# A change to a kernel

A Trainium2 kernel in Tile for eight cores. Each change is traced through the code before it is run; then its result is given, and at the end why.

## The inputs

From the reference program:

~~~python
kernel_name = 'mk_seq_preln_d1_jaxref_r4_6d8ef3'
~~~

The reference program's inputs, by name, type and shape, before any split over the cores:

~~~text
L0_attn_x: bfloat16 [8, 512, 512]
L0_attn_Wq: bfloat16 [512, 512]
L0_attn_Wk: bfloat16 [128, 512]
L0_attn_Wv: bfloat16 [128, 512]
L0_attn_memory: bfloat16 [128, 128]
L0_attn_memory_norm: bfloat16 [128, 1]
L0_attn_memory_weight: bfloat16 [1]
L0_ffn_router_w: bfloat16 [16, 512]
L0_ffn_e_bias: bfloat16 [16]
L0_ffn_gate_up_proj: bfloat16 [16, 384, 512]
L0_ffn_down_proj: bfloat16 [16, 512, 192]
L0_ffn_shared_gate_w: bfloat16 [192, 512]
L0_ffn_shared_up_w: bfloat16 [192, 512]
L0_ffn_shared_down_w: bfloat16 [512, 192]
~~~

## The kernel

This version passes the check below. Lines that stand in the diff are not repeated here, as marked.

~~~python
from concourse import bass, mybir
from concourse.masks import make_identity
BF = mybir.dt.bfloat16
F32 = mybir.dt.float32
U32 = mybir.dt.uint32
# ... lines 6 to 11 stand in the diff
def input_shard_spec():
    ax = ("core_a", "core_b", "hbm")
    return {
        "L0_attn_x": (ax, None, None),
        "L0_ffn_gate_up_proj": (ax, None, None),
        "L0_ffn_down_proj": (ax, None, None),
    }
def kernel(tc, ins, outs):
    nc = tc.nc
    out = outs[0]
# ... lines 22 to 56 stand in the diff
            de = dwn[e].rearrange("(b p) i -> p b i", p=128)
            nc.sync.dma_start(out=Dn[:, e], in_=de[:, :, 0:128])
            nc.sync.dma_start(out=Dt[:, :, 64 * e:64 * e + 64], in_=de[:, :, 128:192])
# ... lines 60 to 101 stand in the diff
        ve = cp.tile([128, NST], F32, name="ve")
# ... lines 103 to 233 stand in the diff
                for i in range(2):
                    q = 2 * hf + i
                    V.scalar_tensor_tensor(out=xa[:, 128 * q:128 * (q + 1)], in0=ps[:, i, 0:128],
# ... lines 237 to 276 stand in the diff
            m2 = wp.tile([128, 2], F32, name="m2")
            V.bn_aggr(out=m2[:], in_=bs[:])
            v2 = wp.tile([128, 1], F32, name="v2")
# ... lines 280 to 301 stand in the diff
            S.activation(out=th[:], in_=lg[:], func=ACT.Tanh, scale=0.5)
            sc = wp.tile([128, 16], F32, name="sc")
            V.tensor_scalar(out=sc[:], in0=th[:], scalar1=0.5, scalar2=0.5, op0=ALU.mult, op1=ALU.add)
            sel = wp.tile([128, 16], F32, name="sel")
            V.tensor_tensor(out=sel[:], in0=sc[:], in1=eb32[:], op=ALU.add)
            mx = wp.tile([128, 8], F32, name="mx")
            ix = wp.tile([128, 8], U32, name="ix")
            V.max_with_indices(out_max=mx[:], out_indices=ix[:], in_=sel[:])
            ixf = wp.tile([128, 4, 1], F32, name="ixf")
            V.tensor_copy(out=ixf[:, :, 0], in_=ix[:, 0:4])
            eq = wp.tile([128, 4, 16], F32, name="eq")
            V.tensor_tensor(out=eq[:], in0=iota[:], in1=ixf[:].to_broadcast([128, 4, 16]), op=ALU.is_equal)
            mk = wp.tile([128, 16], F32, name="mk")
            V.tensor_reduce(out=mk[:], in_=eq[:].rearrange("p a b -> p b a"), axis=AX.X, op=ALU.add)
            cm = wp.tile([128, 16], F32, name="cm")
            sm = wp.tile([128, 1], F32, name="sm")
            V.scalar_tensor_tensor(out=cm[:], in0=mk[:], scalar=1.0, in1=sc[:], op0=ALU.mult, op1=ALU.mult,
                                   accum_out=sm[:])
# ... lines 320 to 331 stand in the diff
            scr = dp.tile([16, 128], BF, name=f"scr{st}")
            nc.sync.dma_start(out=scr[:, :], in_=cs[:])
            cb = wp.tile([128, 24, 128], BF, name="cb")
            nc.sync.dma_start(out=cb[:, 0:16, :], in_=scr[:, :].partition_broadcast(128))
# ... lines 336 to 347 stand in the diff
            tt_ = wp.tile([128, 2, 128], BF, name="tt", bufs=3)
            S.activation(out=tt_[:], in_=gu[:, :, 0, :], func=ACT.Tanh, scale=0.5)
            B = wp.tile([128, 2, 128], BF, name="B", bufs=3)
            ci = pairs[2 * b][1]
            if ci is None:
                V.tensor_scalar(out=B[:], in0=gu[:, :, 1, :], scalar1=0.5, scalar2=None, op0=ALU.mult)
            else:
                V.tensor_tensor(out=B[:], in0=gu[:, :, 1, :], in1=state[("cb", st)][:, ci:ci + 2, :], op=ALU.mult)
            A = wp.tile([128, 2, 128], BF, name="A", bufs=3)
            V.scalar_tensor_tensor(out=A[:], in0=tt_[:], scalar=1.0, in1=gu[:, :, 0, :], op0=ALU.add, op1=ALU.mult)
            h = wp.tile([128, 2, 128], BF, name="h", bufs=4)
            V.tensor_tensor(out=h[:], in0=A[:], in1=B[:], op=ALU.mult)
            state[("h", st, b)] = h
        def moe_dn(st, b):
            if b == 0:
                state[("y", st)] = pp.tile([128, 512], F32, name="y", tag="y")
            y = state[("y", st)]
            h = state.pop(("h", st, b))
            for i in range(2):
                w = pairs[2 * b + i][0]
# ... lines 368 to 412 stand in the diff
~~~

## The check

Each version is built for the chip and then run in the instruction-level simulator with its race detector on. The run must end, and the outputs must be finite and agree with the reference within bounds. A version can fail by a data race, a semaphore race, a deadlock, NaN or inf, wrong values, a read of memory that it has not written, or a refusal by the build. The simulator fills memory that was never written with NaN and refuses most reads of bytes that still belong to an earlier tile. Tile gives a tile its slot at its first write; tiles of one tag take their slots in the order in which the code first writes them, while other ready work may be reordered; a deadlock over slots is found when the kernel is built.

## Change 1, to the kernel above

~~~diff
--- before.py
+++ after.py
@@ -6,6 +6,7 @@
 ALU = mybir.AluOpType
 ACT = mybir.ActivationFunctionType
 AX = mybir.AxisListType
+ET = mybir.EngineType
 PSUM = bass.MemoryType.PSUM
 NST = 4
 EPS = 1e-5
@@ -22,35 +23,37 @@
     x = ins["L0_attn_x"]
     with (
         tc.tile_pool(name="const", bufs=1) as cp,
+        tc.tile_pool(name="work", bufs=2) as wp,
         tc.tile_pool(name="psum", bufs=1, space=PSUM) as pp,
         tc.tile_pool(name="dram", bufs=1, space=bass.MemoryType.DRAM) as dp,
     ):
-        _body(tc, nc, ins, out, x, cp, pp, dp)
-def _body(tc, nc, ins, out, x, cp, pp, dp):
+        _body(tc, nc, ins, out, x, cp, wp, pp, dp)
+def _body(tc, nc, ins, out, x, cp, wp, pp, dp):
     V, S, G, T = nc.vector, nc.scalar, nc.gpsimd, nc.tensor
     E = [cp.tile([128, 8, 1536], BF, name=f"E{j}") for j in range(3)]
-    outg = [dp.tile([8, 128, 512], BF, name=f"outg{s}") for s in range(NST)]
-    with tc.collective(
-        replica_groups=[list(range(8))],
-        shared_outs=[t[:] for t in E] + [t[:, :, :] for t in outg],
-        sems=3 + NST,
-    ) as cc:
-        startup = tc.tile_pool(name="startup", bufs=1)
-        sp = startup.__enter__()
-        wp = sp
+    outg = [dp.tile([8, 128, 512], BF, name=f"outg{s}") for s in range(NST - 1)]
+    outl = cp.tile([128, 8, 512], BF, name="outl")
+    with (
+        tc.collective(
+            replica_groups=[list(range(8))],
+            shared_outs=[t[:] for t in E] + [t[:, :, :] for t in outg] + [outl[:]],
+            sems=3 + NST,
+        ) as cc,
+        tc.manual_schedule(engines={ET.PE, ET.Activation, ET.DVE}),
+    ):
         xin = cp.tile([128, NST, 512], BF, name="xin")
         for st in range(NST):
             nc.sync.dma_start(out=xin[:, st, :], in_=x[0, st * 128:(st + 1) * 128, :])
-        wq = sp.tile([128, 4, 512], BF, name="wq")
-        nc.scalar.dma_start(out=wq[:], in_=ins["L0_attn_Wq"].rearrange("(q p) h -> p q h", p=128))
-        wkv = sp.tile([128, 2, 512], BF, name="wkv")
+        wkv = cp.tile([128, 2, 512], BF, name="wkv")
         nc.scalar.dma_start(out=wkv[:, 0, :], in_=ins["L0_attn_Wk"][:, :])
         nc.scalar.dma_start(out=wkv[:, 1, :], in_=ins["L0_attn_Wv"][:, :])
+        wq = cp.tile([128, 4, 512], BF, name="wq")
+        nc.scalar.dma_start(out=wq[:], in_=ins["L0_attn_Wq"].rearrange("(q p) h -> p q h", p=128))
         gup = ins["L0_ffn_gate_up_proj"]
         dwn = ins["L0_ffn_down_proj"]
-        GU = sp.tile([128, 6, 512], BF, name="GU")
-        Dn = sp.tile([128, 2, 4, 128], BF, name="Dn")
-        Dt = sp.tile([128, 4, 128], BF, name="Dt")
+        GU = cp.tile([128, 6, 512], BF, name="GU")
+        Dn = cp.tile([128, 2, 4, 128], BF, name="Dn")
+        Dt = cp.tile([128, 4, 128], BF, name="Dt")
         for e in range(2):
             ge = gup[e].rearrange("(a r) h -> r a h", a=2)
             nc.sync.dma_start(out=GU[:, 2 * e:2 * e + 2, :], in_=ge[0:128])
@@ -60,42 +63,65 @@
         for e in range(2):
             ge = gup[e].rearrange("(a r) h -> r a h", a=2)
             nc.sync.dma_start(out=GU[64 * e:64 * e + 64, 4:6, :], in_=ge[128:192])
+        dum = cp.tile([128, 1], F32, name="dum")
+        V.memset(dum[:], 0.0)
+        S.activation(out=dum[:], in_=dum[:], func=ACT.Exp)
+        ident = cp.tile([128, 128], BF, name="ident")
+        make_identity(nc, ident[:])
+        id32 = cp.tile([128, 128], F32, name="id32")
+        G.tensor_copy(out=id32[:], in_=ident[:])
+        mhalf = cp.tile([128, 4], F32, name="mhalf")
+        G.memset(mhalf[:], -0.5)
+        ones = cp.tile([128, 128], BF, name="ones")
+        V.memset(ones[:], 1.0)
+        on32 = cp.tile([128, 128], F32, name="on32")
+        V.memset(on32[:], 1.0)
+        wkT = cp.tile([128, 4, 2, 4, 2, 16], BF, name="wkT")
+        G.memset(wkT[:], 0.0)
+        vA = cp.tile([128, 4, 8, 17], BF, name="vA")
+        G.memset(vA[:, :, :, 16:17], 1.0)
+        mwb = cp.tile([128, 1], BF, name="mwb")
+        nc.scalar.dma_start(out=mwb[:], in_=ins["L0_attn_memory_weight"][:].partition_broadcast(128))
         memN = cp.tile([128, 129], BF, name="memN")
         nc.scalar.dma_start(out=memN[:, 0:128], in_=ins["L0_attn_memory"][:, :])
         nc.scalar.dma_start(out=memN[:, 128:129], in_=ins["L0_attn_memory_norm"][:, :])
-        mwb = cp.tile([128, 1], BF, name="mwb")
-        nc.scalar.dma_start(out=mwb[:], in_=ins["L0_attn_memory_weight"][:].partition_broadcast(128))
-        SG = sp.tile([128, 4, 512], BF, name="SG")
+        SG = cp.tile([128, 4, 512], BF, name="SG")
         G.memset(SG[64:128, 2:4, :], 0.0)
-        SD = sp.tile([128, 4, 256], BF, name="SD")
+        SD = cp.tile([128, 4, 256], BF, name="SD")
         G.memset(SD[:, :, 192:256], 0.0)
         for a, nm in ((0, "L0_ffn_shared_gate_w"), (1, "L0_ffn_shared_up_w")):
             nc.sync.dma_start(out=SG[:, a, :], in_=ins[nm][0:128, :])
             nc.sync.dma_start(out=SG[0:64, 2 + a, :], in_=ins[nm][128:192, :])
         nc.sync.dma_start(out=SD[:, :, 0:192], in_=ins["L0_ffn_shared_down_w"].rearrange("(b p) i -> p b i", p=128))
-        rw = sp.tile([128, 512], BF, name="rw")
+        rw = cp.tile([128, 512], BF, name="rw")
         G.memset(rw[:], 0.0)
-        nc.scalar.dma_start(out=rw[0:16, :], in_=ins["L0_ffn_router_w"][:, :])
+        nc.sync.dma_start(out=rw[0:16, :], in_=ins["L0_ffn_router_w"][:, :])
         ebb = cp.tile([128, 16], BF, name="ebb")
-        nc.scalar.dma_start(out=ebb[:], in_=ins["L0_ffn_e_bias"][:].partition_broadcast(128))
-        ident = cp.tile([128, 128], BF, name="ident")
-        make_identity(nc, ident[:])
-        mhalf = cp.tile([128, 4], F32, name="mhalf")
-        G.memset(mhalf[:], -0.5)
-        half = cp.tile([128, 128], BF, name="half")
-        G.memset(half[:], 0.5)
+        nc.sync.dma_start(out=ebb[:], in_=ins["L0_ffn_e_bias"][:].partition_broadcast(128))
         iota = cp.tile([128, 4, 16], F32, name="iota")
         G.iota(iota[:], pattern=[[0, 4], [1, 16]], base=0, channel_multiplier=0, allow_small_or_imprecise_dtypes=True)
-        eb32 = cp.tile([128, 16], F32, name="eb32")
-        V.tensor_copy(out=eb32[:], in_=ebb[:])
-        wt = cp.tile([128, 1], F32, name="wt")
-        S.activation(out=wt[:], in_=mwb[:], func=ACT.Tanh, scale=0.5)
-        wv = cp.tile([128, 1], F32, name="wv")
-        V.tensor_scalar(out=wv[:], in0=wt[:], scalar1=0.5, scalar2=0.5, op0=ALU.mult, op1=ALU.add)
-        w1m = cp.tile([128, 1], F32, name="w1m")
-        V.tensor_scalar(out=w1m[:], in0=wt[:], scalar1=-0.5, scalar2=0.5, op0=ALU.mult, op1=ALU.add)
+        TAGS = ["gu", "y", "gu", "S", "pv", "S"]
+        tpi = [0]
+        def tp_psum(tags):
+            tpi[0] += 1
+            tag = tags[tpi[0] % len(tags)]
+            return pp.tile([128, 4, 128], BF, name="tp", tag=tag, bufs=1 if tag in ("y", "pv") else 2)
+        def tp4(dst, srcs, eng, tags=TAGS):
+            ps = tp_psum(tags)
+            for i, s_ in enumerate(srcs):
+                T.transpose(ps[:, i, :], s_, ident[:])
+            if dst is None:
+                return ps
+            if eng is V:
+                V.tensor_copy(out=dst, in_=ps[:])
+            else:
+                S.copy(out=dst, in_=ps[:])
+        def blk(t, n=4):
+            return [t[:, 128 * k:128 * (k + 1)] for k in range(n)]
+        xT = cp.tile([128, 4, 512], BF, name="xT")
         mv = cp.tile([128, NST, 2], F32, name="mv")
         for st in range(NST):
+            tp4(xT[:, :, st * 128:(st + 1) * 128], blk(xin[:, st, :]), S)
             bs = wp.tile([128, 6], F32, name="bs")
             V.bn_stats(out=bs[:], in_=xin[:, st, :])
             V.bn_aggr(out=mv[:, st, :], in_=bs[:])
@@ -103,131 +129,99 @@
         V.tensor_scalar(out=ve[:], in0=mv[:, :, 1], scalar1=EPS, scalar2=None, op0=ALU.add)
         rs = cp.tile([128, NST], F32, name="rs")
         G.tensor_tensor(out=rs[:], in0=ve[:], in1=mhalf[:], op=ALU.pow)
-        xn32 = sp.tile([128, NST, 512], F32, name="xn32")
-        xnh = sp.tile([128, NST, 512], BF, name="xnh")
-        xnl = sp.tile([128, NST, 512], BF, name="xnl")
+        psk = tp4(None, blk(wkv[:, 0, :]), None)
+        for e in range(2):
+            V.tensor_copy(out=wkT[:, :, e, :, e, :],
+                          in_=psk[:].rearrange("p k (m e d) -> p k m e d", m=4, e=2)[:, :, :, e, :])
+        wvT = cp.tile([128, 4, 128], BF, name="wvT")
+        tp4(wvT[:], blk(wkv[:, 1, :]), S)
+        Dm = cp.tile([128, NST, 128], BF, name="Dm")
         for st in range(NST):
-            V.tensor_scalar(out=xnh[:, st, :], in0=xin[:, st, :], scalar1=mv[:, st, 0:1], scalar2=rs[:, st:st + 1],
-                            op0=ALU.subtract, op1=ALU.mult)
-        for st in range(NST):
-            V.tensor_scalar(out=xn32[:, st, :], in0=xin[:, st, :], scalar1=mv[:, st, 0:1], scalar2=rs[:, st:st + 1],
-                            op0=ALU.subtract, op1=ALU.mult)
-            G.tensor_tensor(out=xnl[:, st, :], in0=xn32[:, st, :], in1=xnh[:, st, :], op=ALU.subtract)
-        ring = [0]
-        TAGS = ["S", "gu", "S", "gu"]
-        def evac(dst, src):
-            ring[0] += 1
-            if ring[0] % 2:
-                V.tensor_copy(out=dst, in_=src)
-            else:
-                S.copy(out=dst, in_=src)
-        tpi = [0]
-        def tp4(dst, srcs):
-            tpi[0] += 1
-            tag = TAGS[tpi[0] % 4]
-            ps = pp.tile([128, 4, 128], BF, name="tp", tag=tag, bufs=2)
-            for i, s_ in enumerate(srcs):
-                T.transpose(ps[:, i, :], s_, ident[:])
-            evac(dst, ps[:])
-        def blk(t, n=4):
-            return [t[:, 128 * k:128 * (k + 1)] for k in range(n)]
+            V.tensor_scalar(out=Dm[:, st, :], in0=ident[:], scalar1=mv[:, st, 0:1], scalar2=None, op0=ALU.mult)
         wqT = cp.tile([128, 4, 4, 128], BF, name="wqT")
         for q in range(4):
-            tp4(wqT[:, q], blk(wq[:, q, :]))
-        wkT = cp.tile([128, 2, 4, 8, 16], BF, name="wkT")
-        G.memset(wkT[:], 0.0)
-        psk = pp.tile([128, 4, 128], BF, name="tp", tag="S", bufs=2)
-        for k in range(4):
-            T.transpose(psk[:, k, :], wkv[:, 0, 128 * k:128 * (k + 1)], ident[:])
-        pskv = psk[:].rearrange("p k (m e d) -> p k m e d", m=4, e=2)
+            tp4(wqT[:, q], blk(wq[:, q, :]), (S, V)[q % 2])
+        Rd = cp.tile([128, NST, 128], F32, name="Rd")
+        for st in range(NST):
+            V.tensor_scalar(out=Rd[:, st, :], in0=id32[:], scalar1=rs[:, st:st + 1], scalar2=None, op0=ALU.mult)
+        nwk = cp.tile([128, 3, 128], BF, name="nwk")
+        ps = pp.tile([128, 3, 128], F32, name="wsk", tag="gu", bufs=2)
         for e in range(2):
             for k in range(4):
-                dst = wkT[:, e, k].rearrange("p (m e) d -> p m e d", e=2)[:, :, e, :]
-                evac(dst, pskv[:, k, :, e, :])
-        wvT = cp.tile([128, 4, 128], BF, name="wvT")
-        tp4(wvT[:], blk(wkv[:, 1, :]))
-        xTh = cp.tile([128, 4, 512], BF, name="xTh")
-        xTl = cp.tile([128, 4, 512], BF, name="xTl")
-        for st in range(NST):
-            tp4(xTh[:, :, st * 128:(st + 1) * 128], blk(xnh[:, st, :]))
-        kT = cp.tile([128, 2, 512], BF, name="kT")
+                T.matmul(ps[:, e, :], lhsT=ones[:], rhs=wkT[:, k, e].rearrange("p m e d -> p (m e d)"),
+                         start=(k == 0), stop=(k == 3))
+        for k in range(4):
+            T.matmul(ps[:, 2, :], lhsT=ones[:], rhs=wvT[:, k, :], start=(k == 0), stop=(k == 3))
+        S.activation(out=nwk[:], in_=ps[:], func=ACT.Copy, scale=-1.0)
+        nwq = cp.tile([128, 4, 128], BF, name="nwq")
+        ps = pp.tile([128, 4, 128], F32, name="wsq", tag="y")
+        for k in range(4):
+            T.matmul(ps[:], lhsT=ones[:], rhs=wqT[:, :, k, :], start=(k == 0), stop=(k == 3))
+        S.activation(out=nwq[:], in_=ps[:], func=ACT.Copy, scale=-1.0)
+        kps = []
         for e in range(2):
             ps = pp.tile([128, 512], F32, name="prj", tag="S", bufs=2)
             for k in range(4):
-                T.matmul(ps[:], lhsT=wkT[:, e, k].rearrange("p h d -> p (h d)"), rhs=xTh[:, k, :],
-                         start=(k == 0), stop=(k == 3))
-            evac(kT[:, e, :], ps[:])
-        vA = cp.tile([128, 4, 8, 17], BF, name="vA")
-        G.memset(vA[:, :, :, 16:17], 1.0)
-        psv = pp.tile([128, 4, 128], F32, name="prjv", tag="gu", bufs=2)
-        for tt in range(4):
-            for k in range(4):
-                T.matmul(psv[:, tt, :], lhsT=xTh[:, k, tt * 128:(tt + 1) * 128], rhs=wvT[:, k, :],
-                         start=(k == 0), stop=(k == 3))
-        V.tensor_scalar(out=vA[:, :, :, 0:16], in0=psv[:].rearrange("p t (h d) -> p t h d", h=8), scalar1=w1m[:, 0:1],
-                        scalar2=None, op0=ALU.mult)
-        for st in range(NST):
-            tp4(xTl[:, :, st * 128:(st + 1) * 128], blk(xnl[:, st, :]))
-        qT = cp.tile([128, 4, 512], BF, name="qT")
-        sgh = cp.tile([128, 4, 512], BF, name="sgh")
-        sgl = cp.tile([128, 4, 512], BF, name="sgl")
-        for q in range(4):
-            ps = pp.tile([128, 512], F32, name="prj", tag="S" if q % 2 else "gu", bufs=2)
-            for k in range(4):
-                T.matmul(ps[:], lhsT=wqT[:, q, k, :], rhs=xTh[:, k, :], start=(k == 0), stop=False)
-            for k in range(4):
-                T.matmul(ps[:], lhsT=wqT[:, q, k, :], rhs=xTl[:, k, :], start=False, stop=(k == 3))
-            S.copy(out=qT[:, q, :], in_=ps[:])
-            mn = wp.tile([128, 512], F32, name="mn")
-            V.tensor_scalar(out=mn[:], in0=ps[:], scalar1=0.0, scalar2=None, op0=ALU.min)
-            ex = wp.tile([128, 512], F32, name="ex")
+                T.matmul(ps[:], lhsT=wkT[:, k, e].rearrange("p m e d -> p (m e d)"), rhs=xT[:, k, :],
+                         start=(k == 0), stop=False)
+            T.matmul(ps[:], lhsT=nwk[:, e, :], rhs=Dm[:].rearrange("p s t -> p (s t)"), start=False, stop=True)
+            kps.append(ps)
+        rsb = cp.tile([128, 512], F32, name="rsb")
+        ps = pp.tile([128, 512], F32, name="rsp", tag="gu", bufs=2)
+        T.matmul(ps[:], lhsT=on32[:], rhs=Rd[:].rearrange("p s t -> p (s t)"), start=True, stop=True)
+        S.copy(out=rsb[:], in_=ps[:])
+        kT = cp.tile([128, 2, 512], BF, name="kT")
+        for e in range(2):
+            V.tensor_tensor(out=kT[:, e, :], in0=kps[e][:], in1=rsb[:], op=ALU.mult)
+        wt = cp.tile([128, 1], F32, name="wt")
+        S.activation(out=wt[:], in_=mwb[:], func=ACT.Tanh, scale=0.5)
+        wv = cp.tile([128, 1], F32, name="wv")
+        V.tensor_scalar(out=wv[:], in0=wt[:], scalar1=0.5, scalar2=0.5, op0=ALU.mult, op1=ALU.add)
+        w1m = cp.tile([128, 1], F32, name="w1m")
+        V.tensor_scalar(out=w1m[:], in0=wt[:], scalar1=-0.5, scalar2=0.5, op0=ALU.mult, op1=ALU.add)
+        vsc = cp.tile([128, NST], F32, name="vsc")
+        V.tensor_scalar(out=vsc[:], in0=rs[:], scalar1=w1m[:, 0:1], scalar2=None, op0=ALU.mult)
+        state = {}
+        def q_mm(st):
+            ss = slice(st * 128, (st + 1) * 128)
+            ps = pp.tile([128, 4, 128], F32, name="q", tag="gu", bufs=2)
+            for q in range(4):
+                for k in range(4):
+                    T.matmul(ps[:, q, :], lhsT=wqT[:, q, k, :], rhs=xT[:, k, ss], start=(k == 0), stop=False)
+                T.matmul(ps[:, q, :], lhsT=nwq[:, q, :], rhs=Dm[:, st, :], start=False, stop=True)
+            q32 = wp.tile([128, 4, 128], F32, name="q32", bufs=1)
+            V.tensor_tensor(out=q32[:], in0=ps[:], in1=rsb[:, ss].unsqueeze(1).to_broadcast([128, 4, 128]),
+                            op=ALU.mult)
+            qT = wp.tile([128, 4, 128], BF, name="qT")
+            V.tensor_copy(out=qT[:], in_=q32[:])
+            state[("q32", st)] = q32
+            state[("qT", st)] = qT
+        def q_sig(st):
+            q32 = state.pop(("q32", st))
+            mn = wp.tile([128, 4, 128], F32, name="mn", bufs=1)
+            V.tensor_scalar(out=mn[:], in0=q32[:], scalar1=0.0, scalar2=None, op0=ALU.min)
+            ex = wp.tile([128, 4, 128], F32, name="ex", bufs=1)
             S.activation(out=ex[:], in_=mn[:], func=ACT.Exp)
-            sg = wp.tile([128, 512], F32, name="sg")
-            V.scalar_tensor_tensor(out=sg[:], in0=ex[:], scalar=-1.0, in1=ps[:], op0=ALU.add, op1=ALU.max)
-            V.tensor_copy(out=sgh[:, q, :], in_=sg[:])
-            G.tensor_tensor(out=sgl[:, q, :], in0=sg[:], in1=sgh[:, q, :], op=ALU.subtract)
-        einc = []
-        for j in range(3):
-            mine = cp.tile([128, 3, 4, 128], BF, name=f"mine{j}")
-            for a in range(2):
-                tp4(mine[:, a], blk(GU[:, 2 * j + a, :]))
-            if j < 2:
-                srcs = [Dn[:, j, b, :] for b in range(4)]
-            else:
-                srcs = [Dt[:, b, :] for b in range(4)]
-            tp4(mine[:, 2], srcs)
-            einc.append(cc.remote_dma_broadcast_einops(
-                E[j][:], mine[:].rearrange("p a b c -> p (a b c)"), remote_sem=cc.sems[j], repeat="R p f -> S p R f"))
-        shw = []
-        for j in range(2):
-            t = cp.tile([128, 3, 4, 128], BF, name=f"shw{j}")
-            for a in range(2):
-                tp4(t[:, a], blk(SG[:, 2 * j + a, :]))
-            tp4(t[:, 2], [SD[:, b, 128 * j:128 * (j + 1)] for b in range(4)])
-            shw.append(t[:].rearrange("p a b c -> p (a b c)"))
-        rT = cp.tile([128, 4, 128], BF, name="rT")
-        tp4(rT[:], blk(rw[:]))
-        for j in range(3):
-            cc.wait_inc(cc.sems[j], einc[j], acquire=[E[j][:]])
-        startup.__exit__(None, None, None)
-        work = tc.tile_pool(name="work", bufs=2)
-        wp = work.__enter__()
-        pairs = [(shw[0], None), (shw[1], None)]
-        for j in range(3):
-            for R in range(8):
-                pairs.append((E[j][:, R, :], j * 8 + R))
-        NB = len(pairs) // 2
-        state = {}
+            state[("ex", st)] = (ex, q32)
+        def q_sig2(st):
+            ex, q32 = state.pop(("ex", st))
+            sg = wp.tile([128, 4, 128], F32, name="sg", bufs=1)
+            V.scalar_tensor_tensor(out=sg[:], in0=ex[:], scalar=-1.0, in1=q32[:], op0=ALU.add, op1=ALU.max)
+            sgh = wp.tile([128, 4, 128], BF, name="sgh", bufs=1)
+            V.tensor_copy(out=sgh[:], in_=sg[:])
+            sgl = wp.tile([128, 4, 128], BF, name="sgl", bufs=1)
+            G.tensor_tensor(out=sgl[:], in0=sg[:], in1=sgh[:], op=ALU.subtract)
+            state[("sg", st)] = (sgh, sgl)
         def xa_stage(st):
-            ss = slice(st * 128, (st + 1) * 128)
+            sgh, sgl = state.pop(("sg", st))
             xa = wp.tile([128, 512], F32, name="xa")
             rd = wp.tile([128, 4], F32, name="rd")
             for hf in range(2):
                 ps = pp.tile([128, 2, 129], F32, name="nd", tag="gu", bufs=2)
                 for i in range(2):
                     q = 2 * hf + i
-                    T.matmul(ps[:, i, :], lhsT=sgh[:, q, ss], rhs=memN[:], start=True, stop=False)
-                    T.matmul(ps[:, i, :], lhsT=sgl[:, q, ss], rhs=memN[:], start=False, stop=True)
+                    T.matmul(ps[:, i, :], lhsT=sgh[:, q, :], rhs=memN[:], start=True, stop=False)
+                    T.matmul(ps[:, i, :], lhsT=sgl[:, q, :], rhs=memN[:], start=False, stop=True)
                 V.reciprocal(out=rd[:, 2 * hf:2 * hf + 2], in_=ps[:, :, 128])
                 V.tensor_scalar(out=rd[:, 2 * hf:2 * hf + 2], in0=rd[:, 2 * hf:2 * hf + 2], scalar1=wv[:, 0:1],
                                 scalar2=None, op0=ALU.mult)
@@ -237,40 +231,46 @@
                                            scalar=rd[:, q:q + 1], in1=xin[:, st, 128 * q:128 * (q + 1)],
                                            op0=ALU.mult, op1=ALU.add)
             state[("xa", st)] = xa
-            state[("x2", st)] = wp.tile([128, 512], F32, name="x2", bufs=3)
-        def qk_stage(st, q, e):
-            ss = slice(st * 128, (st + 1) * 128)
+        def qk(st, i):
+            q, e = i // 2, i % 2
+            qT = state[("qT", st)]
             sp = [pp.tile([128, 2, 512], F32, name="S", tag="S", bufs=2) for _ in range(2)]
-            for tt in range(4):
-                for m in range(4):
-                    rows = slice(32 * m, 32 * m + 32)
-                    T.matmul(sp[m // 2][:, m % 2, tt * 128:(tt + 1) * 128], lhsT=kT[rows, e, tt * 128:(tt + 1) * 128],
-                             rhs=qT[rows, q, ss], start=True, stop=True, tile_position=(32 * m, 0))
-            Ps = []
-            for i in range(2):
-                P = wp.tile([128, 2, 512], BF, name="P", bufs=4)
-                S.activation(out=P[:], in_=sp[i][:], func=ACT.Exp, scale=0.25)
-                Ps.append(P)
-            state[("P", st, q, e)] = Ps
-        def pv_stage(st, q, e):
-            Ps = state.pop(("P", st, q, e))
+            if st == 0:
+                order = [(m, tt) for h in range(2) for tt in range(4) for m in (2 * h, 2 * h + 1)]
+            else:
+                order = [(m, tt) for tt in range(4) for m in range(4)]
+            for m, tt in order:
+                rows = slice(32 * m, 32 * m + 32)
+                T.matmul(sp[m // 2][:, m % 2, tt * 128:(tt + 1) * 128], lhsT=kT[rows, e, tt * 128:(tt + 1) * 128],
+                         rhs=qT[rows, q, :], start=True, stop=True, tile_position=(32 * m, 0))
+            state[("S", st, i)] = sp
+            state[("P", st, i)] = []
+        def ex(st, i, half):
+            P = wp.tile([128, 2, 512], BF, name="P", bufs=4)
+            S.activation(out=P[:], in_=state[("S", st, i)][half][:], func=ACT.Exp, scale=0.25)
+            state[("P", st, i)].append(P)
+        def pv(st, i):
+            q, e = i // 2, i % 2
+            Ps = state.pop(("P", st, i))
+            if i == 0:
+                state[("x2", st)] = wp.tile([128, 512], F32, name="x2", bufs=3)
             if e == 0:
                 state["pv"] = pp.tile([128, 8, 17], F32, name="pv", tag="pv")
-            pv = state["pv"]
+            pvt = state["pv"]
             for m in range(4):
                 h = 2 * m + e
                 for tt in range(4):
-                    T.matmul(pv[:, h, :], lhsT=Ps[m // 2][:, m % 2, tt * 128:(tt + 1) * 128], rhs=vA[:, tt, h, :],
+                    T.matmul(pvt[:, h, :], lhsT=Ps[m // 2][:, m % 2, tt * 128:(tt + 1) * 128], rhs=vA[:, tt, h, :],
                              start=(tt == 0), stop=(tt == 3))
             if e == 1:
                 rc = wp.tile([128, 8, 1], F32, name="rc")
-                V.reciprocal(out=rc[:], in_=pv[:, :, 16:17])
+                V.reciprocal(out=rc[:], in_=pvt[:, :, 16:17])
                 at = wp.tile([128, 8, 16], F32, name="at")
-                V.tensor_tensor(out=at[:], in0=pv[:, :, 0:16], in1=rc[:].to_broadcast([128, 8, 16]), op=ALU.mult)
+                V.tensor_tensor(out=at[:], in0=pvt[:, :, 0:16], in1=rc[:].to_broadcast([128, 8, 16]), op=ALU.mult)
                 fs = slice(128 * q, 128 * (q + 1))
                 V.tensor_tensor(out=state[("x2", st)][:, fs], in0=at[:].rearrange("p h d -> p (h d)"),
                                 in1=state[("xa", st)][:, fs], op=ALU.add)
-        def post_stage(st):
+        def post_a(st):
             x2 = state[("x2", st)]
             bs = wp.tile([128, 6], F32, name="bs")
             V.bn_stats(out=bs[:], in_=x2[:])
@@ -280,22 +280,31 @@
             V.tensor_scalar(out=v2[:], in0=m2[:, 1:2], scalar1=EPS, scalar2=None, op0=ALU.add)
             r2 = wp.tile([128, 1], F32, name="r2")
             G.tensor_tensor(out=r2[:], in0=v2[:], in1=mhalf[:, 0:1], op=ALU.pow)
-            n32 = wp.tile([128, 512], F32, name="n32")
+            state[("ln2", st)] = (m2, r2)
+        def post_b(st):
+            x2 = state[("x2", st)]
+            m2, r2 = state.pop(("ln2", st))
+            nh = wp.tile([128, 512], BF, name="nh", bufs=1)
+            V.tensor_scalar(out=nh[:], in0=x2[:], scalar1=m2[:, 0:1], scalar2=r2[:, 0:1], op0=ALU.subtract,
+                            op1=ALU.mult)
+            n32 = wp.tile([128, 512], F32, name="n32", bufs=1)
             V.tensor_scalar(out=n32[:], in0=x2[:], scalar1=m2[:, 0:1], scalar2=r2[:, 0:1], op0=ALU.subtract,
                             op1=ALU.mult)
-            nh = wp.tile([128, 512], BF, name="nh")
-            V.tensor_copy(out=nh[:], in_=n32[:])
-            nl = wp.tile([128, 512], BF, name="nl")
-            V.tensor_tensor(out=nl[:], in0=n32[:], in1=nh[:], op=ALU.subtract)
+            nl = wp.tile([128, 512], BF, name="nl", bufs=1)
+            G.tensor_tensor(out=nl[:], in0=n32[:], in1=nh[:], op=ALU.subtract)
+            state[("n", st)] = (nh, nl)
+        def post_c(st):
+            nh, nl = state.pop(("n", st))
             ps = pp.tile([128, 8, 128], BF, name="x2tp", tag="gu", bufs=2)
             for i, src in enumerate((nh, nl)):
                 for k in range(4):
                     T.transpose(ps[:, 4 * i + k, :], src[:, 128 * k:128 * (k + 1)], ident[:])
             x2T = wp.tile([128, 8, 128], BF, name="x2T")
-            S.copy(out=x2T[:, 0:4], in_=ps[:, 0:4])
-            V.tensor_copy(out=x2T[:, 4:8], in_=ps[:, 4:8])
+            V.tensor_copy(out=x2T[:], in_=ps[:])
             state[("x2T", st)] = x2T
-            lg = pp.tile([128, 16], F32, name="lg", tag="pv")
+        def post_d(st):
+            x2T = state[("x2T", st)]
+            lg = pp.tile([128, 16], F32, name="lg", tag="gu", bufs=2)
             for i in range(8):
                 T.matmul(lg[:], lhsT=x2T[:, i, :], rhs=rT[:, i % 4, 0:16], start=(i == 0), stop=(i == 7))
             th = wp.tile([128, 16], F32, name="th")
@@ -320,12 +329,13 @@
             V.tensor_scalar(out=sm[:], in0=sm[:], scalar1=1e-20, scalar2=None, op0=ALU.add)
             rr = wp.tile([128, 1], F32, name="rr")
             V.reciprocal(out=rr[:], in_=sm[:])
-            cw = wp.tile([128, 128], BF, name="cw")
-            G.memset(cw[:], 0.0)
+            cw = cws[st % 2]
             V.tensor_scalar(out=cw[:, 0:16].rearrange("p (j r) -> p r j", j=2),
                             in0=cm[:].rearrange("p (r j) -> p r j", j=2), scalar1=rr[:, 0:1], scalar2=0.5,
                             op0=ALU.mult, op1=ALU.mult)
-            cps = pp.tile([128, 128], BF, name="ctp", tag="pv")
+        def post_e(st):
+            cw = cws[st % 2]
+            cps = pp.tile([128, 128], BF, name="ctp", tag="gu", bufs=2)
             T.transpose(cps[:], cw[:], ident[:])
             cs = wp.tile([16, 128], BF, name="cs")
             V.tensor_copy(out=cs[:], in_=cps[0:16, :])
@@ -336,12 +346,18 @@
             nc.sync.dma_start(out=cb[0:64, 16:24, :], in_=scr[0:8, :].partition_broadcast(64))
             nc.sync.dma_start(out=cb[64:128, 16:24, :], in_=scr[8:16, :].partition_broadcast(64))
             state[("cb", st)] = cb
+        shw = [cp.tile([128, 3, 4, 128], BF, name=f"shw{j}") for j in range(2)]
+        pairs = [(shw[j][:].rearrange("p a b c -> p (a b c)"), None) for j in range(2)]
+        for j in range(3):
+            for R in range(8):
+                pairs.append((E[j][:, R, :], j * 8 + R))
+        NB = len(pairs) // 2
         def moe_gu(st, b):
             x2T = state[("x2T", st)]
             gu = pp.tile([128, 2, 2, 128], F32, name="gu", tag="gu", bufs=2)
-            for i in range(2):
-                w = pairs[2 * b + i][0]
-                for a in range(2):
+            for a in range(2):
+                for i in range(2):
+                    w = pairs[2 * b + i][0]
                     for k in range(4):
                         T.matmul(gu[:, i, a, :], lhsT=w[:, a * 512 + k * 128:a * 512 + (k + 1) * 128],
                                  rhs=x2T[:, k, :], start=(k == 0), stop=(k == 3))
@@ -368,45 +384,150 @@
                 T.matmul(y[:], lhsT=h[:, i, :], rhs=w[:, 1024:1536], start=(b == 0 and i == 0),
                          stop=(b == NB - 1 and i == 1))
             if b == NB - 1:
-                o = wp.tile([128, 512], BF, name="o")
+                o = wp.tile([128, 512], BF, name="o", bufs=1)
                 V.tensor_tensor(out=o[:], in0=y[:], in1=state[("x2", st)][:], op=ALU.add)
-                inc = cc.remote_dma_broadcast_einops(outg[st][:, :, :], o[:], remote_sem=cc.sems[3 + st],
-                                                     repeat="R p f -> S R p f")
-                cc.wait_inc(cc.sems[3 + st], inc, acquire=[outg[st][:, :, :]])
-                nc.sync.dma_start(out=out[:, st * 128:(st + 1) * 128, :], in_=outg[st][:, :, :])
-        def attn_steps(st):
-            yield lambda: xa_stage(st)
-            bl = [(q, e) for q in range(4) for e in range(2)]
-            for i in range(len(bl) + 1):
-                def step(i=i):
-                    if i < len(bl):
-                        qk_stage(st, *bl[i])
-                    if i > 0:
-                        pv_stage(st, *bl[i - 1])
-                yield step
-            yield lambda: post_stage(st)
-        def moe_steps(st):
-            D = 2
-            for b in range(NB + D):
-                def step(b=b):
-                    if b < NB:
-                        moe_gu(st, b)
-                    if b >= D:
-                        moe_dn(st, b - D)
-                yield step
-        for f in attn_steps(0):
-            f()
-        for st in range(NST):
-            mo = list(moe_steps(st))
-            at = list(attn_steps(st + 1)) if st + 1 < NST else []
-            na, nm = len(at), len(mo)
-            ia = 0
-            for i, f in enumerate(mo):
-                while ia < na and ia * nm <= i * na:
-                    at[ia]()
-                    ia += 1
+                rows = slice(st * 128, (st + 1) * 128)
+                if st < NST - 1:
+                    og = outg[st][:, :, :]
+                    inc = cc.remote_dma_broadcast_einops(og, o[:], remote_sem=cc.sems[3 + st],
+                                                         repeat="R p f -> S R p f")
+                    cc.wait_inc(cc.sems[3 + st], inc, acquire=[og])
+                    nc.sync.dma_start(out=out[:, rows, :], in_=og)
+                else:
+                    inc = cc.remote_dma_broadcast_einops(outl[:], o[:], remote_sem=cc.sems[3 + st],
+                                                         repeat="R p f -> S p R f")
+                    cc.wait_inc(cc.sems[3 + st], inc, acquire=[outl[:]])
+                    nc.sync.dma_start(out=out[:, rows, :].rearrange("r p f -> p r f"), in_=outl[:])
+        q_mm(0)
+        psv = pp.tile([128, 4, 128], F32, name="prjv", tag="y")
+        for tt in range(4):
+            for k in range(4):
+                T.matmul(psv[:, tt, :], lhsT=xT[:, k, tt * 128:(tt + 1) * 128], rhs=wvT[:, k, :],
+                         start=(k == 0), stop=False)
+            T.matmul(psv[:, tt, :], lhsT=Dm[:, tt, :], rhs=nwk[:, 2, :], start=False, stop=True)
+        qk(0, 0)
+        ex(0, 0, 0)
+        ex(0, 0, 1)
+        for tt in range(4):
+            V.tensor_scalar(out=vA[:, tt, :, 0:16], in0=psv[:, tt, :].rearrange("p (h d) -> p h d", h=8),
+                            scalar1=vsc[:, tt:tt + 1], scalar2=None, op0=ALU.mult)
+        einc = [None] * 3
+        minet = [None] * 3
+        FT = ["gu", "y", "gu"]
+        def exp_w(j, a):
+            if minet[j] is None:
+                minet[j] = cp.tile([128, 3, 4, 128], BF, name=f"mine{j}")
+            mine = minet[j]
+            if a < 2:
+                srcs = blk(GU[:, 2 * j + a, :])
+            elif j < 2:
+                srcs = [Dn[:, j, b, :] for b in range(4)]
+            else:
+                srcs = [Dt[:, b, :] for b in range(4)]
+            tp4(mine[:, a], srcs, V, FT)
+            if a == 2:
+                einc[j] = cc.remote_dma_broadcast_einops(
+                    E[j][:], mine[:].rearrange("p a b c -> p (a b c)"), remote_sem=cc.sems[j],
+                    repeat="R p f -> S p R f")
+                cc.wait_inc(cc.sems[j], einc[j], acquire=[E[j][:]])
+        def shr_w(j, a):
+            if a < 2:
+                tp4(shw[j][:, a], blk(SG[:, 2 * j + a, :]), V, FT)
+            else:
+                tp4(shw[j][:, 2], [SD[:, b, 128 * j:128 * (j + 1)] for b in range(4)], V, FT)
+        rT = cp.tile([128, 4, 128], BF, name="rT")
+        fill = [lambda j=j, a=a: exp_w(j, a) for j in range(3) for a in range(3)]
+        fill.insert(0, lambda: q_sig(0))
+        fill.insert(2, lambda: q_sig2(0))
+        fill.insert(4, lambda: xa_stage(0))
+        fill += [lambda j=j, a=a: shr_w(j, a) for j in range(2) for a in range(3)]
+        fill += [lambda: tp4(rT[:], blk(rw[:]), V, FT)]
+        fill += [lambda: q_mm(1), lambda: q_sig(1), lambda: q_sig2(1)]
+        nf = len(fill)
+        done = 0
+        for i in range(1, 9):
+            if i < 8:
+                qk(0, i)
+                ex(0, i, 0)
+                ex(0, i, 1)
+            lim = (i * nf) // 8
+            while done < lim:
+                fill[done]()
+                done += 1
+            pv(0, i - 1)
+        eb32 = cp.tile([128, 16], F32, name="eb32")
+        V.tensor_copy(out=eb32[:], in_=ebb[:])
+        cws = [cp.tile([128, 128], BF, name=f"cw{i}") for i in range(2)]
+        for t in cws:
+            G.memset(t[:], 0.0)
+        def pieces(st):
+            L = []
+            for i in range(9):
+                L.append((i if i < 8 else None, i - 1 if i else None, st))
+            return L
+        att = []
+        for st in range(1, NST):
+            for i in range(8):
+                att.append((st, i))
+        posts = []
+        stream = []
+        for n, (st, i) in enumerate(att):
+            pre = [lambda st=st, i=i: qk(st, i)]
+            mid0 = [lambda st=st, i=i: ex(st, i, 0)]
+            mid1 = [lambda st=st, i=i: ex(st, i, 1)]
+            tail = []
+            if n > 0:
+                ps_, pi = att[n - 1]
+                tail.append(lambda a=ps_, b=pi: pv(a, b))
+            stream.append([pre, mid0, mid1, tail])
+        def hook(n, f):
+            stream[n][3].append(f)
+        hook(0, lambda: post_a(0))
+        hook(0, lambda: xa_stage(1))
+        hook(1, lambda: post_b(0))
+        hook(2, lambda: post_c(0))
+        hook(2, lambda: post_d(0))
+        hook(3, lambda: post_e(0))
+        for st in (1, 2):
+            base = 8 * (st - 1)
+            hook(base + 4, lambda st=st: q_mm(st + 1))
+            hook(base + 5, lambda st=st: q_sig(st + 1))
+            hook(base + 6, lambda st=st: q_sig2(st + 1))
+            hook(base + 7, lambda st=st: xa_stage(st + 1))
+            hook(base + 8, lambda st=st: post_a(st))
+            hook(base + 9, lambda st=st: post_b(st))
+            hook(base + 10, lambda st=st: post_c(st))
+            hook(base + 11, lambda st=st: post_d(st))
+            hook(base + 12, lambda st=st: post_e(st))
+        fin = [lambda: pv(3, 7), lambda: post_a(3), lambda: post_b(3), lambda: post_c(3), lambda: post_d(3),
+               lambda: post_e(3)]
+        for f in fin:
+            stream.append([[], [], [], [f]])
+        moes = [(st, b) for st in range(NST) for b in range(NB)]
+        D = 2
+        LEAD = 5
+        si = 0
+        def run(item, g=None):
+            pre, m0, m1, tail = item if item else ([], [], [], [])
+            for f in pre + m0:
                 f()
-            while ia < na:
-                at[ia]()
-                ia += 1
-        work.__exit__(None, None, None)
+            if g is not None and g < len(moes):
+                moe_gu(*moes[g])
+            for f in m1 + tail:
+                f()
+            if g is not None and g >= D and g - D < len(moes):
+                moe_dn(*moes[g - D])
+        while si < LEAD:
+            run(stream[si])
+            si += 1
+        rate = 8 / 11
+        acc = 0.0
+        for g in range(len(moes) + D):
+            acc += rate
+            item = None
+            if acc >= 1 and si < len(stream):
+                item = stream[si]
+                si += 1
+                acc -= 1
+            run(item, g)
+        assert si == len(stream)
~~~

### Trace

1. The hunks, in order.
- Header: adds `ET`.
- Pools: `wp` opens at the top with bufs=2, and the startup pool goes, so all its tiles join `cp`. `outl` [128,8,512] BF replaces the fourth `outg`. `tc.manual_schedule` fixes the order of PE, Activation and DVE.
- Setup: constants, `tp4` with tags S, gu, y, pv, and raw `xT`.
- Projections: layernorm is folded in through `Dm`, `Rd`, `nwk`, `nwq`, `rsb`. New PSUM tiles are `wsk` and `rsp` (gu), `wsq` and `prjv` (y), and `prj` (S).
- Stages: `q_mm`, `q_sig`, `q_sig2`, `qk`, `ex`, `pv`, `post_a` to `post_e`; `lg` and `ctp` move to tag gu.
- Output: the last slice goes through `outl`.
- Driver: `fill`, `stream`, `hook`, `run`.

2. PSUM. S is [128,2,512] F32, two banks, times 2 = 4. gu holds at most 2048 bytes (`q`, `gu`, `x2tp`), times 2 = 2. y is 1 and pv is 1. The total is 8 of 8 banks. In `tp_psum`, `bufs=1 if tag in ("y", "pv") else 2` agrees with every other use of those tags.

3. SBUF may be tight, so it is added up in bytes per partition, tiles rounded to 32.
- `cp`: E 73728, outl 8192, xin 4096, wkv 2048, wq 4096, GU 6144, Dn 2048, Dt 1024 = 101376.
- dum 32, ident 256, id32 512, mhalf 32, ones 256, on32 512, wkT 2048, vA 1088, mwb 32, memN 288 = 106432.
- SG 4096, SD 2048, rw 1024, ebb 32, iota 256, xT 4096, mv/ve/rs 96 = 118080.
- wvT 1024, Dm 1024, wqT 4096, Rd 2048, nwk 768, nwq 1024, rsb 2048, kT 2048, four small 128 = 132288.
- shw 6144, mine 9216, rT 1024, eb32 64, cws 512 = 149248.
- `wp`: bs 64, q32 2048, qT 2048, mn/ex/sg 6144, sgh/sgl 2048, xa 4096, rd 64, P 8192, x2 6144, rc 64, at 1024 = 31936.
- m2/v2/r2 192, nh 1024, n32 2048, nl 1024, x2T 4096 = 40320.
- Router tiles 1472, cs 512, cb 12288, tt/B/A 4608, h 2048, o 1024 = 62272.

The sum is 211520. The Trainium skill's SBUF page puts the usable space at about 208 KiB, or 212992. It fits with about 1,300 bytes left; any scratch inside the builder is not printed.

4. Is the folded layernorm right? `nwk[:, e, :]` holds minus the column sum on every partition. `Dm` is the diagonal of means, so `lhsT=nwk[:, e, :], rhs=Dm` adds −wsum[hd]·mean[t]. `on32` against diagonal `Rd` gives rs[t] on all partitions, and `kT` is the product. For V, `lhsT=Dm[:, tt, :], rhs=nwk[:, 2, :]` gives −mean[t]·wsum, scaled per row by `vsc` = rs·w1m. `q_mm` matches. Rounding the means and sums to BF touches only a small correction, while `xT` is an exact copy of the BF input. The old high/low split is therefore not needed.

5. `wkT` is now [p,k,e,m,e',16]. The copy `wkT[:, :, e, :, e, :]` takes `psk[... m e d]` at e, so head 2m+e lands where `kT` rows 32m expect it; the other half stays zero from the G memset. `ps[:, e, :]` in `wsk` runs whole groups in turn. A later start clears bits, not data, by the Trainium skill's PSUM page, and no earlier group is still open. The same closes `wsq`, `q` and `prjv`.

6. Row tiles in `qk`: the bank is `sp[m // 2][:, m % 2]`, so each m has its own 2 KiB bank in both orders. Different row tiles never share a bank, as that page requires.

7. Can fixed engine order deadlock on slots? `prj` takes both S slots, and `kT` reads them on V before `qk(0, 0)`. That read needs `rsb`, made from `rsp` in gu, whose earlier occupants `wsk` and `tp` are already read. `wsq` (y) is read by S before `prjv`. `prjv` is read by V before the first `fill` entry, so FT's y is free. Each gu tile (`q`, `nd`, `x2tp`, `lg`, `ctp`, `gu`) is read inside its own stage, before the next one is written.

8. `fill` has 9+3+6+1+3 = 22 entries. At i=1 lim is 2: `q_sig(0)` and a transpose. At i=2 lim is 5, so `q_sig2(0)` and `xa_stage(0)` run before `pv(0, 1)` needs `xa`. At i=8 lim is 22, so `q_mm(1)`, `q_sig(1)` and `q_sig2(1)` are done before `qk(1, 0)` and `xa_stage(1)`.

9. P has 4 slots: item n writes two and `pv` of n−1 frees two in n's tail, before n+1. S: `ex(...,0)` then `moe_gu` then `ex(...,1)`, both before the next `qk`. pv: written at e=0, read at e=1, with nothing else on the tag by then.

10. Rates. `stream` has 24+6 = 30 items, 5 led. Item 5+k runs near g = ceil(11(k+1)/8)−1; float rounding may shift it by one. NB = 13, so 54 trips.
- `x2T(1)` item 10 at g=8, `cb(1)` item 12 at g=10 or 11; needed from g=13.
- `x2T(2)` item 18 at g=19, `cb(2)` item 20 at g=21 or 22; needed from 26.
- `x2T(3)` item 27 at g=31, `cb(3)` item 29 at g=34; needed from 39.

All 30 items run, so the assert holds.

11. Slot reuse on those trips. `x2T(2)` at 19 needs `x2T(0)`, last read at g=12. `x2T(3)` at 31 needs `x2T(1)`, last read at 25. `cb` follows the same bounds. x2 has three slots: `x2(3)` is first written in item 18, g=19, and `x2(0)` is last read at `moe_dn(0, 12)`, g=14. `xa(2)` in item 7 follows `pv(0, 7)`; `xa(3)` in item 15 follows `pv(1, 7)` in item 8. The bufs=1 tiles (q32, mn, ex, sg, sgh, sgl, nh, n32, nl, o) each have their reader queued before the next writer. `post_a(1)` is hooked behind `pv(1, 7)` in item 8's tail, the right order.

12. Collectives. Each `E[j]` has its own semaphore, its send precedes its wait, and `acquire=[E[j][:]]` precedes `moe_gu` at b=1. Could a peer write `outl` too early? It is a `cp` tile with its own tag and no earlier tenant, like E. The `"R p f -> S p R f"` form is the one used for E, and the final store transposes only the DRAM view. How `wait_inc` picks its engine is not printed. Every core sends j before it must wait on j, so no cycle appears across cores.

13. Operand rules. G reads only SBUF in `sgl`, `nl` and `id32`. V takes one PSUM tensor in `kT` and `q32`. The `on32`/`Rd` matmul has F32 on both sides and 512 columns. The removed `half`, `xnh` and `xTl` have no reader left. `cws` and `rT` exist before any `post_d` runs.

14. Weighing: no fault was found. What remains is the margin of about 1,300 bytes and the unprinted behaviour of `manual_schedule`. The riskiest new access is the remote write into `outl`, closed by `acquire=[outl[:]]` and by its unshared slot. The forecast is a pass.

Verdict before the run: it passes the check (chance of passing: 80 in 100).

### Result

The version passed the check.

## Why change 1 passed

A near version deadlocked:

~~~text
concourse.bass_interp.DeadlockException: Deadlock detected!
Tile ctp_1098 (needed by I-1099, InstMatmult from kernel.py::339) is waiting for a slot of tag 'pv' of pool 'psum' (bufs=1); all of that tag's slots are held by pv_1081.
If the tiles on a line above must be live at the same time, raise bufs= for their tag or give some of them another tag.
Core 0, ins I-1101, InstTensorCopy from kernel.py::341 deadlocked waiting for instruction I-1099, InstMatmult from kernel.py::339 to complete in instruction I-1101
Core 0, ins I-1103, InstDMACopy from kernel.py::343 deadlocked waiting for instruction I-1101, InstTensorCopy from kernel.py::341 to complete in instruction I-1103
[cut]
~~~

From that version to this one:

~~~diff
--- before.py
+++ after.py
@@ -305,5 +305,5 @@
         def post_d(st):
             x2T = state[("x2T", st)]
-            lg = pp.tile([128, 16], F32, name="lg", tag="pv")
+            lg = pp.tile([128, 16], F32, name="lg", tag="gu", bufs=2)
             for i in range(8):
                 T.matmul(lg[:], lhsT=x2T[:, i, :], rhs=rT[:, i % 4, 0:16], start=(i == 0), stop=(i == 7))
@@ -336,5 +336,5 @@
         def post_e(st):
             cw = cws[st % 2]
-            cps = pp.tile([128, 128], BF, name="ctp", tag="pv")
+            cps = pp.tile([128, 128], BF, name="ctp", tag="gu", bufs=2)
             T.transpose(cps[:], cw[:], ident[:])
             cs = wp.tile([16, 128], BF, name="cs")
~~~

The weakest place is the single `pv` slot. `pv` creates its tile at `e == 0` and its last V read comes at `e == 1`, one stream item later, so the slot stays held between items. `hook(3, lambda: post_e(0))` runs in just such a gap. Item 3's tail is `pv(1, 2)`, which opens a tile, then `post_e(0)`; `pv(1, 3)` comes only in item 4. `tag="gu", bufs=2` on `cps` keeps the transpose off that slot, and a gu tile is read inside its own stage.

The near version had `tag="pv"` there. Its message names `ctp_1098` waiting while `pv_1081` holds the slot. `tc.manual_schedule` lists `ET.PE`, so the transpose stands ahead of the matmuls that would finish `pv_1081`: a cycle. That `pv_1081` is the `pv(1, 2)` tile is likely.

`lg` on `pv` would get through at item 2, after `pv(1, 1)`, but would meet an open tile at item 11, after `pv(2, 2)` (not run alone).

In the original kernel both tiles were on `pv` safely: `post_stage` was yielded after the last `pv_stage`, and the next attention began later.

The rule on slots comes from the message and code.

On a chip. No chip run of this version is shown, and a pass in the simulator leaves that open.

The trace in hindsight. The forecast was right. Step 9 decided it: "written at e=0, read at e=1, with nothing else on the tag by then", together with step 7, which has `lg` and `ctp` in gu, each read within its own stage.

No step that carries the verdict is false. Step 1 is wrong in two details: not all the startup pool's tiles join `cp`, since `xn32`, `xnh` and `xnl` are removed and `bs`, `mn`, `ex` and `sg` go to `wp`; and `prj` and `prjv` are not new PSUM tiles, since the kernel before had both. Step 3 counts the pools as the code has them. The recount agrees: 211520 bytes with about 1,300 left, 22 fill entries, 30 stream items, 54 trips.

Step 14 called `outl` the riskiest access; the near run shows the `ctp` slot was closer to failing. Step 12 rested on an unprinted matter, how `wait_inc` picks its engine: by default it executes nothing and holds no engine, and later accesses to the acquired buffers wait. The pass settles the space margin, `manual_schedule` and the numerical fold on the simulator.

To carry over. When engine order is fixed and stages are interleaved, check for each one-slot PSUM tag whether its tile stays live from one item to the next, and whether any tile hooked into that gap shares the tag.
